# A change to a kernel

A Trainium2 kernel in raw Bass. Each change is traced through the code before it is run; then its result is given, and at the end why.

## The inputs

The reference program's inputs, by name, type and shape:

~~~text
L0_attn_x: float32 [8, 512, 128]
L0_attn_Wq: float32 [128, 1024]
L0_attn_bq: float32 [1024]
L0_attn_Wk: float32 [128, 64]
L0_attn_bk: float32 [64]
L0_attn_Wv: float32 [128, 64]
L0_attn_bv: float32 [64]
L0_attn_Wo: float32 [1024, 128]
L0_attn_bo: float32 [128]
L0_ffn_gate_w: float32 [128, 8]
L0_ffn_gate_b: float32 [8]
L0_ffn_w1: float32 [8, 128, 128]
L0_ffn_b1: float32 [8, 128]
L0_ffn_w2: float32 [8, 128, 128]
L0_ffn_b2: float32 [8, 128]
L0_ffn_w3: float32 [8, 128, 128]
L0_ffn_b3: float32 [8, 128]
~~~

## The kernel

This version passes the check below. Parts that the changes do not touch are left out, as marked.

~~~python
from contextlib import ExitStack
import concourse.bass as bass
from concourse import mybir
F32 = mybir.dt.float32
F32R = mybir.dt.float32r
ALU = mybir.AluOpType
ACT = mybir.ActivationFunctionType
AX = mybir.AxisListType
P = 128
EPS = 1e-5
def wait(engine, semaphore, value):
    if isinstance(value, int) and value <= 0:
# ... lines 13 to 16 left out
def macaron_kernel(nc, x, Wq, bq, Wk, bk, Wv, bv, Wo, bo, gate_w, gate_b, w1, b1, w2, b2, w3, b3, out):
    B, S, D = x.shape
    E = gate_w.shape[1]
    DK = Wk.shape[1]
    H = Wq.shape[1] // DK
    TPB = S // P
    NT = B * TPB
    NCH = H * DK // P
    SLOT = 32
    GROUPS = B // TPB
    QUADS = H // TPB
    HPQ = H // QUADS
    PAIRS = HPQ // 2
    UNITS = PAIRS * TPB
    NQ = B * QUADS
# ... lines 32 to 34 left out
    with ExitStack() as ctx:
        def sb(name, shape, dt=F32):
            return ctx.enter_context(nc.sbuf_tensor(name, shape, dt))
        def sem(name):
            return ctx.enter_context(nc.semaphore(name))
        xs = sb("xs", [P, NT, D])
        ident = sb("ident", [P, P])
# ... lines 42 to 49 left out
        wos = sb("wos", [P, NCH, D])
        R_B1, R_B2, R_B3, R_BQ, R_BO, R_BK, ROWS = 0, E, 2 * E, 3 * E, 3 * E + NCH, 3 * E + NCH + 1, 3 * E + NCH + 2
        bcol = sb("bcol", [P, ROWS])
# ... lines 53 to 73 left out
        US = sb("sum_picksT", [P, 2, PAIRS, 2, S])
# ... lines 75 to 88 left out
        QH, QL = (R[:, TPB * u:TPB * (u + 1), :].rearrange("p (g c) s -> p g c s", g=2) for u in range(2))
        XA = R[:, 2 * TPB:2 * TPB + 2, :]
        KH = R[:, 2 * TPB + 2:2 * TPB + 4, :]
        KL = R[:, 2 * TPB + 4:2 * TPB + 6, :]
        NEG = sb("NEG", [P, P], F32R)
# ... lines 94 to 97 left out
        OT = sb("OT_xnT", [P, NCH, S])
        OZ = sb("OZ", [P, 2, PAIRS, S])
        SZ = sb("SZ", [P, S])
# ... lines 101 to 105 left out
        yT = t2[:, 1, :]
        PT = picksT.rearrange("p u b t -> p (u b t)").rearrange("p (n s) -> p n s", s=S)
        turned = US[:, 1, 0, :, :].rearrange("p h s -> p (h s)")
        indT = turned[:, 0:GROUPS * P].rearrange("p (g t) -> p g t", g=GROUPS)
        wTs = sb("wTs", [P, P])
# ... lines 111 to 118 left out
        MR = sb("MR", [P, 2, PAIRS, S], F32R)
# ... lines 120 to 128 left out
        ring = [pair("ring0"), pair("ring1"), pair("ring2"), pair("ring3")]
# ... lines 130 to 135 left out
        s_wa = sem("attn_weights_loaded")
# ... lines 137 to 160 left out
        s_axn, s_xt, s_xtd, s_xal = sem("a_xn_done"), sem("a_x_turned"), sem("xaT_ready"), sem("xa_low")
        s_kf, s_kh, s_kl = sem("k_filled"), sem("k_high"), sem("k_low")
        s_vf, s_v = sem("v_filled"), sem("v_ready")
        s_qf, s_qh, s_ql = sem("q_filled"), sem("q_high"), sem("q_low")
        s_s, s_max = sem("scores_for_max"), sem("max_done")
        s_mf, s_mt, s_mrow = sem("max_turned"), sem("max_rounded"), sem("max_row_placed")
        s_st, s_exp = sem("scoresT_done"), sem("exp_done")
        s_ua, s_sf, s_sz = sem("exp_added"), sem("sums_filled"), sem("sums_taken")
# ... lines 169 to 175 stand in the diff
        s_nmr = sem("shift_ready")
        s_en, s_et, s_ex = sem("early_xn_done"), sem("early_x_turned"), sem("early_xnT_ready")
        s_u, s_uc = sem("update_added"), sem("update_copied")
        block = ctx.enter_context(nc.Block())
        def ring_table():
            uses, drained_by = {}, []
            def use(name, *drains):
                assert name not in uses
                uses[name] = len(drained_by)
                drained_by.append(drains)
            def slot(name):
                return (uses[name] + 1) % len(ring)
            def wait_drained(engine, name):
                if uses[name] >= len(ring):
                    for semaphore, value in drained_by[uses[name] - len(ring)]:
                        engine.wait_ge(semaphore, value)
            return use, slot, wait_drained
        use0, slot0, wait_drained0 = ring_table()
        use, slot, wait_drained = ring_table()
        def order(g):
            todo = []
            for u in range(UNITS):
                if g + 1 < NQ:
                    todo.append(("max", g + 1, u))
                if g >= 0:
                    todo.append(("scores", g, u))
            return todo
        def use_of(what, g, u):
            use((what, g, u), ((s_max if what == "max" else s_exp), UNITS * g + u + 1))
        def misc(b, i):
            todo = []
            if i == 1 and b + 1 < B:
# ... lines 208 to 215 stand in the diff
        EARLY = {(NQ - 9, 0): [("turn", 0)], (NQ - 9, 1): [("logits", 0), ("turn", 1)], (NQ - 8, 0): [("logits", 1), ("turn", 2)],
                 (NQ - 8, 1): [("logits", 2), ("turn", 3)], (NQ - 7, 0): [("logits", 3)], (NQ - 4, 0): [("probs", 0)],
                 (NQ - 3, 0): [("picks", 0)]}
# ... lines 219 to 221 left out
        EARLY_DRAINS = {"logits": lambda b: (F[1]["lgs_rows"], b + 1), "turn": lambda b: (s_ex, b + 1),
                        "probs": lambda b: (F[1]["wtk_ready"], 1), "picks": lambda b: (F[1]["wT_ready"], 1)}
        def early_bank(g, k, kind):
            return ring[slot(("gate", g, k))][:, 1 if kind == "logits" else 0, :]
        def full_steps(g):
            b, i = g // QUADS, g % QUADS
# ... lines 228 to 230 left out
            if projects(g):
                steps.append("out")
            if (g, 0) in EARLY:
                steps.append("gate0")
            if g == NQ - 1:
                steps.append("first_turns")
            steps += ["turn", "weigh"]
            if (g, 1) in EARLY:
# ... lines 239 to 245 stand in the diff
        def quad_order(g):
            todo = order(g)
            if g == 0:
                todo.insert(2, ("half", 0, 1))
            return todo
        for what, g, u in first_order():
            if what == "q":
                use(("q", g), (s_ql, PAIRS * (g + 1)))
            elif what == "half":
                use(("half", u), (s_mt, u + 1))
            else:
                use_of(what, g, u)
        for g in range(NQ):
            for what, of, u in quad_order(g):
                if what == "half":
                    use(("half", u), (s_mt, u + 1))
                else:
                    use_of(what, of, u)
            b, i = g // QUADS, g % QUADS
            for what in full_steps(g):
                if what == "turn":
                    use(("turn", g), *([(s_sz, g)] if g else []), *([(s_mt, g + 3)] if g + 1 < NQ else []))
                elif what == "weigh":
                    use(("weigh", g), (s_oz, PAIRS * (g + 1)))
                elif what == "q":
                    use(("q", g + 2), (s_ql, PAIRS * (g + 3)))
                elif what in ("gate0", "gate1"):
                    k = int(what[-1])
                    use(("gate", g, k), *(EARLY_DRAINS[kind](nb) for kind, nb in EARLY[g, k]))
# ... lines 275 to 281 stand in the diff
            k = [what for what, _ in misc(g // QUADS, g % QUADS)].index(kind)
            return ring[slot(("misc", g))][:, k, :]
        TAIL = {0: [("reciprocals", NQ - 1), ("turn", 2), ("normal", 3)],
# ... lines 285 to 291 stand in the diff
                8: [("logits", 7), ("largest", 1), ("exp", 1)],
                9: [("invert_sum", 1), ("probs", 1)],
                10: [("turn_probs", 1), ("choose", 0)],
# ... lines 295 to 297 left out
        GATE1 = {0: [("moments", 2), ("root", 2)],
                 1: [("invert", 2), ("normal", 4)],
                 2: [("turn", 4), ("normal", 5)],
                 3: [("turn", 5), ("logits", 4), ("normal", 6)],
                 4: [("turn", 6), ("logits", 5), ("normal", 7)],
                 5: [("turn", 7), ("logits", 6)],
                 6: [("logits", 7), ("largest", 1), ("exp", 1)],
# ... lines 305 to 310 left out
        def unit_steps(f):
# ... lines 312 to 315 left out
            for u in range(NU):
                if u + 2 < NU:
                    steps += [("layer1", u + 2), ("split", u + 2)]
                if u + 1 < NU:
                    steps.append(("layer2", u + 1))
                steps.append(("layer3", u))
                steps += (TAIL if f else GATE1).get(u, [])
            return steps
        def rows_count(f, b):
            return b + 1 if f else b + 1 - TPB
        UNIT_USES = {"layer1": lambda f, u: [(F[f]["h1_ready"], u + 1)], "layer2": lambda f, u: [(F[f]["relu2_done"], 2 * u + 2)],
# ... lines 327 to 333 stand in the diff
        for b in range(0, TPB, 2):
            use0(("turns", b), (F[0]["x_high"], b + 2))
        use0("logits", (F[0]["gate_exp"], 1))
# ... lines 337 to 340 left out
        for kind, arg in unit_steps(0):
            if kind in UNIT_USES:
                use0((kind, arg), *UNIT_USES[kind](0, arg))
        for kind, arg in unit_steps(1):
            if kind in UNIT_USES:
                use(("late", kind, arg), *UNIT_USES[kind](1, arg))
        def unit_pair(f, kind, arg):
            return ring[slot(("late", kind, arg)) if f else slot0((kind, arg))]
# ... lines 349 to 353 left out
        def expert_pair(f, layer, u):
            return unit_pair(f, f"layer{layer}", u)
# ... lines 356 to 359 left out
        PARTS = [slice(0, 2 * TPB), slice(2 * TPB, NT // 2), slice(NT // 2, NT), slice(0, TPB), slice(TPB, 3 * TPB), slice(3 * TPB, NT), slice(0, NT // 2),
                 slice(NT // 2, NT - TPB), slice(NT - TPB, NT)]
        @block.sync
        def _(sp):
            def load_x(b):
                sp.dma_start(xs[:, TPB * b:TPB * (b + 1), :], x[b].rearrange("(p j) d -> p j d", p=P)).then_inc(s_x[b], 16)
            def load_split(k):
                src = Wq if k == 3 else (w1, w2, w3)[k].rearrange("e d o -> d e o")
                dst = wraw[k] if k == 3 else wraw[k].rearrange("p (e o) -> p e o", e=E)
                sp.dma_start(dst, src).then_inc(s_w[k], 16)
# ... lines 370 to 372 left out
            sp.wait_ge(s_zero, 1)
            sp.dma_start(gws[:, 0:E], gate_w).then_inc(s_gb, 16)
            for j in range(TPB):
                sp.dma_start(gbc[SLOT * j:SLOT * j + E, :], gate_b.rearrange("(e c) -> e c", c=1)).then_inc(s_gb, 16)
# ... lines 377 to 380 left out
            load_split(3)
            for c in range(2):
# ... lines 383 to 388 stand in the diff
                             .rearrange("o j p -> (o j p)").partition_broadcast(P)).then_inc(s_wb[e], 16)
            def send_weights(f, g, turned):
                s = F[f]
                sp.wait_ge(s["wT_ready"], g + 1)
                sp.dma_start(wd[g].rearrange("e b j t -> (e b j) t"), turned).then_inc(s["wd_written"], 16)
            def later_weights(f):
                s = F[f]
                for p in range(1, B // 2):
                    for e in range(E):
                        sp.wait_ge(s["l3_drained"], E * (p - 1) + e + 1)
                        if p == GROUPS and e == 0:
                            send_weights(f, 1, GW[f][1]["wT"])
                            sp.wait_ge(s["wd_written"], 16 * 2)
                        load_wb(f, p, e)
            def weights_out():
                send_weights(0, 0, GW[0][0]["wT"])
                sp.wait_ge(F[0]["wd_written"], 16)
# ... lines 406 to 408 left out
            def late_weights():
                sp.wait_ge(F[1]["wd_written"], 16)
                def first(e):
                    sp.wait_ge(s_pv, UNITS * (NQ - 1) + e + 1)
                    sp.wait_ge(s_ua, (TPB - 1) * (PAIRS * (NQ - 1) + e // TPB) + max(e % TPB, 1))
# ... lines 414 to 423 left out
            def place_half(c):
                wait(sp, s_mt, c + 1)
# ... lines 426 to 428 left out
            def place_max_row(g):
                wait(sp, s_mt, g + 2)
# ... lines 431 to 433 left out
            def spread_sums(g):
                wait(sp, s_sz, g + 1)
                wait(sp, s_rc, g)
                for k in range(HPQ):
                    sp.dma_start(zc[16 * k:16 * (k + 1), :], SZ[SLOT * k:SLOT * k + 1, :].rearrange("o (q r) -> o q r", q=16)
                                 ).then_inc(s_zc, 16)
            def send_reciprocals(g):
                wait(sp, s_rc, g + 1)
                sp.dma_start(rzd[g % 2].rearrange("u c (q r) -> (u c q) r", q=16), rc).then_inc(s_rzd, 16)
                wait(sp, s_rzd, 16 * (g + 1))
                wait(sp, s_sc, g - 1)
# ... lines 445 to 447 left out
            def attention():
                sp.wait_ge(s_wl, 4)
                sp.dma_start(wos[:, :, :], Wo.rearrange("(c p) n -> p c n", p=P)).then_inc(s_wo, 16)
# ... lines 451 to 463 left out
            for b in range(B):
                sp.wait_ge(F[1]["x_updated"], b + 1)
                sp.dma_start(out[b].rearrange("(p j) d -> p j d", p=P), xs[:, TPB * b:TPB * (b + 1), :]).then_inc(s_out, 16)
            sp.wait_ge(s_out, 16 * B)
        @block.gpsimd
        def _(pool):
            pool.memset(ident[:, :], 0.0).then_inc(s_id0, 1)
            pool.wait_ge(s_id0, 1)
            pool.affine_select(out=ident[:, :], in_=ident[:, :], compare_op=ALU.not_equal, fill=1.0, base=0,
                               pattern=[[-1, P]], channel_multiplier=1).then_inc(s_id, 1)
            def add_exp(g, c):
                for t in range(1, TPB):
# ... lines 476 to 481 left out
                        first = US[:, g % 2, c, :, :]
                    pool.tensor_tensor(US[:, g % 2, c, :, :], first, PU[:, TPB * c + t, :, :], ALU.add).then_inc(s_ua, 1)
# ... lines 484 to 489 stand in the diff
                    t[:, k, :, :].rearrange("p e o -> p (e o)") for t in (whi, wlo))
                pool.tensor_tensor(lo, wraw[k], hi.bitcast(F32), ALU.subtract).then_inc(s_wl, 1)
# ... lines 492 to 517 left out
            def units(f):
                for stage, arg in unit_steps(f):
                    if stage == "layer2":
                        split2(f, arg)
                    elif stage == "turn":
                        x_low(f, arg)
            def add_update(b):
                pool.wait_ge(s_uc, b)
                xb = xs[:, TPB * b:TPB * (b + 1), :].rearrange("p j d -> p (j d)")
                pool.tensor_tensor(xb, xb, wb1[:, b - 1, :], ALU.add).then_inc(s_u, 1)
            def attention():
# ... lines 529 to 532 left out
                    add_update(b)
                for g in range(NQ):
                    for c in range(PAIRS):
# ... lines 536 to 541 stand in the diff
            weight_low(3)
            attention()
            units(1)
        @block.tensor
        def _(pe):
            def warm(bank, count):
                for _ in range(count):
                    pe.transpose(bank[:, 0:P], ident[:, :], ident[:, :])
# ... lines 550 to 552 left out
            pe.transpose(head_pair("rows")[:, 0, 0:ROWS], brow[:, :], ident[0:ROWS, 0:ROWS]).then_inc(s_bt, 1)
            def product(pair, layer, e, high, low, low_ready=None):
# ... lines 555 to 558 left out
                for k in range(2):
                    if low_ready is not None:
                        pe.wait_ge(*low_ready(k))
                    mm = pe.matmul(pair[:, k, :], whi[:, layer, e, :], low[:, k, :], start=False, stop=True)
                return mm
# ... lines 564 to 594 left out
            def turn_x(f, b, bank):
                s = F[f]
                pe.wait_ge(s["xn_done"], b + 1)
                turn(bank, lambda k: xn[:, b % 2, k, :]).then_inc(s["xn_transposed"], 1)
            def logits(f, b, bank):
# ... lines 600 to 602 left out
            def turn_probs(f, g, bank):
                s = F[f]
                pe.wait_ge(s["probs_ready"], g + 1)
                turn(bank, lambda k: GW[f][g]["prs"][:, P * k:P * (k + 1)]).then_inc(s["probs_transposed"], 1)
            def turn_weights(f, g, bank):
                s = F[f]
                pe.wait_ge(s["wtk_ready"], g + 1)
                pe.transpose(bank, wtk[:, g, :, :].rearrange("p e t -> p (e t)"), ident[:, :]).then_inc(s["picks_transposed"], 1)
            def turn_indicators(bank):
                for g in range(GROUPS):
                    mm = pe.transpose(bank[:, P * g:P * (g + 1)], ind[:, TPB * TPB * g:TPB * TPB * (g + 1), :].rearrange("p t e -> p (t e)"),
                                      ident[:, :])
                return mm
            def head():
# ... lines 617 to 622 left out
                wait_drained0(pe, "logits")
# ... lines 624 to 627 left out
                for e in range(E):
                    mm = pe.matmul(head_pair("rows")[:, 1, e:e + 1], wraw[1][:, P * e:P * (e + 1)], bcol[:, R_B1 + e:R_B1 + e + 1],
                                   start=True, stop=True)
                mm.then_inc(s_b2m, 1)
# ... lines 632 to 639 left out
            def turn(bank, columns):
                for k in range(TPB):
                    mm = pe.transpose(bank[:, P * k:P * (k + 1)], columns(k), ident[:, :])
                return mm
            def early_gate(g, n):
                s = F[1]
                wait_drained(pe, ("gate", g, n))
                for kind, b in EARLY[g, n]:
# ... lines 648 to 651 left out
                    elif kind == "turn":
                        pe.wait_ge(s_en, b + 1)
                        turn(bank, lambda k: xn[:, b % 2, k, :]).then_inc(s_et, 1)
                    elif kind == "probs":
                        pe.wait_ge(s["probs_ready"], 1)
                        turn(bank, lambda k: GW[1][0]["prs"][:, P * k:P * (k + 1)]).then_inc(s["probs_transposed"], 1)
                    else:
                        turn_weights(1, 0, bank[:, 0:P])
            def first_turns():
                s = F[1]
                wait_drained(pe, "first_turns")
                for b in range(2):
                    pe.wait_ge(s["xn_done"], b + 1)
                    turn(ring[slot("first_turns")][:, b, :], lambda k: xn[:, b, k, :]).then_inc(s["xn_transposed"], 1)
            def units(f):
                s = F[f]
                for stage, arg in unit_steps(f):
# ... lines 669 to 674 left out
                    elif stage in UNIT_USES:
                        wait_unit(pe, f, stage, arg)
                        bank, other = (unit_pair(f, stage, arg)[:, k, :] for k in range(2))
                        if stage == "sums":
                            sums(arg, bank)
                        elif stage == "turn":
                            turn_x(f, arg, bank)
                        elif stage == "logits":
# ... lines 683 to 690 stand in the diff
                            turn_weights(f, arg, bank[:, 0:P])
                            turn_indicators(bank[:, P:3 * P]).then_inc(s["picks_transposed"], 1)
                            pe.matmul(other[:, 0:NT * E], ones[:, :], wtk[:, :, :, :].rearrange("p g e t -> p (g e t)"),
                                      start=True, stop=True).then_inc(s["picks_transposed"], 1)
            def update(f):
# ... lines 696 to 698 left out
                pe.transpose(psX[0][:, 0:P], vrep[:, :, :].rearrange("p t e -> p (t e)"), ident[:, :]).then_inc(s["v_transposed"], 1)
# ... lines 700 to 702 left out
            def apply_update(f, b):
# ... lines 704 to 712 left out
                rows = slice(SLOT * (b % TPB), SLOT * (b % TPB + 1))
                pe.matmul(bank[:, :], indT[rows, b // TPB, :], VB[rows].rearrange("p j d -> p (j d)"), start=True, stop=True,
                          tile_position=(rows.start, 0)).then_inc(s["update_done"], 1)
            def x_turn(b, bank):
                pe.wait_ge(s_axn, b + 1)
                for j in range(TPB):
                    mm = pe.transpose(bank[:, P * j:P * (j + 1)], xn[:, 0, j, :], ident[:, :])
                mm.then_inc(s_xt, 1)
# ... lines 721 to 723 left out
            def v_proj(b, bank):
                for j in range(TPB):
                    mm = pe.matmul(bank[:, DK * j:DK * (j + 1)], xaT[:, P * j:P * (j + 1)], wvs[:, :], start=True, stop=True)
                mm.then_inc(s_vf, 1)
            def q_proj(g):
                wait_drained(pe, ("q", g))
                pe.wait_ge(s_xal, g // QUADS + 1)
# ... lines 731 to 738 left out
            def scores_for_max(g, u):
# ... lines 740 to 743 left out
                if u == 0:
                    pe.wait_ge(s_kh, g // QUADS + 1)
                banks = ring[slot(("max", g, u))]
                for par in range(2):
                    rows = slice(DK * par, DK * (par + 1))
                    mm = pe.matmul(banks[:, par, :], QH[rows, g % 2, c, P * j:P * (j + 1)], KH[rows, g // QUADS % 2, :],
                                   start=True, stop=True)
                mm.then_inc(s_s, 1)
            def scores(g, u):
# ... lines 753 to 756 left out
                if u == 0:
                    pe.wait_ge(s_kl, g // QUADS + 1)
# ... lines 759 to 770 left out
                for par, rows in both:
                    mm = pe.matmul(banks[:, par, :], NEG[rows, :], MR[rows, g % 2, c, :], start=False, stop=True)
                mm.then_inc(s_st, 1)
            def sums(g, bank):
                pe.wait_ge(s_ua, (TPB - 1) * PAIRS * (g + 1))
                for par in range(2):
                    for c in range(PAIRS):
                        row = SLOT * (PAIRS * par + c)
                        mm = pe.matmul(bank[row:row + SLOT, :], ones[:, 0:SLOT], US[:, g % 2, c, par, :], start=True, stop=True,
                                       tile_position=(0, row))
                mm.then_inc(s_sf, 1)
            def turn_max(g, bank):
                pe.wait_ge(s_max, UNITS * (g + 1))
                pe.transpose(bank[0:2 * UNITS, 0:P], mx[:, :, :].rearrange("p h u -> p (h u)"), ident[:, :]).then_inc(s_mf, 1)
            def turn_half(c):
                wait_drained(pe, ("half", c))
                pe.wait_ge(s_max, TPB * (c + 1))
                pe.transpose(ring[slot(("half", c))][0:2 * TPB, 1, 0:P], mx0[:, c, :, :].rearrange("p h j -> p (h j)"), ident[:, :]
                             ).then_inc(s_mf, 1)
            def weigh(g, c, t):
                if t == 0:
                    pe.wait_ge(s_v, g // QUADS + 1)
                pe.wait_ge(s_exp, UNITS * g + TPB * c + t + 1)
                for row in range(0, P, SLOT):
                    par, d = row // DK, row % DK
                    mm = pe.matmul(ring[slot(("weigh", g))][row:row + SLOT, c, :], Vn[:, g // QUADS % 2, t, d:d + SLOT],
                                   PU[:, TPB * c + t, par, :], start=(t == 0), stop=(t == TPB - 1), tile_position=(0, row))
                mm.then_inc(s_pv, 1)
            def out_proj(b, bank):
# ... lines 800 to 815 stand in the diff
                x_turn(0, psX[1])
                k_proj(0, psX[0])
                v_proj(0, psX[1])
# ... lines 819 to 822 left out
                pe.wait_ge(s_v, 1)
# ... lines 824 to 830 left out
                for g in range(NQ):
                    b, i = g // QUADS, g % QUADS
# ... lines 833 to 839 left out
                    for step in full_steps(g):
                        if step == "q":
                            q_proj(g + 2)
                            if i == 2 and b + 1 < B:
                                v_proj(b + 1, misc_bank(g, "v"))
                        elif step == "turn":
                            wait_drained(pe, ("turn", g))
                            banks = ring[slot(("turn", g))]
# ... lines 848 to 855 left out
                        elif step == "out":
                            wait_drained(pe, ("out", g))
                            out_proj(b - 1, ring[slot(("out", g))][:, 0, :])
# ... lines 859 to 863 left out
                        else:
                            wait_drained(pe, ("misc", g))
                            if i == 2:
# ... lines 867 to 874 stand in the diff
            attention()
            units(1)
            update(1)
        @block.scalar
        def _(act):
            def relu2(f, u):
# ... lines 881 to 883 left out
                if u == NU - 1:
                    for k in range(2):
                        act.wait_ge(s["h2_ready"], 2 * (u - 1) + k + 1)
                        act.activation(t2[:, k, :], expert_pair(f, 2, u)[:, k, :], ACT.Relu, bias=bcol[:, e:e + 1]
# ... lines 888 to 892 left out
                for k in range(2):
                    wait(act, s["h2_ready"], 2 * (u - 1) + k + 1)
                    act.activation(t2[:, k, :], expert_pair(f, 2, u)[:, k, :], ACT.Relu, bias=bcol[:, e:e + 1]
# ... lines 896 to 905 left out
            def root(k):
                act.wait_ge(s_var, k + 1)
                act.activation(std[:, PARTS[k]], mv[:, PARTS[k], 1], ACT.Sqrt, bias=epsb[:, 0:1]).then_inc(s_std, 1)
# ... lines 909 to 913 left out
            def scaled_probs(f, g):
                s, prs = F[f], GW[f][g]["prs"]
                act.wait_ge(s["sum_inverted"], g + 1)
                act.activation(prs, prs, ACT.Identity, scale=gst[:, g, 2:3]).then_inc(s["probs_ready"], 1)
            def head():
# ... lines 919 to 926 left out
                act.copy(bcol[:, :], head_pair("rows")[:, 0, 0:ROWS]).then_inc(s_bc, 1)
# ... lines 928 to 930 left out
                act.activation(nb1[:, :], bcol[:, R_B1:R_B1 + E], ACT.Identity, scale=-1.0).then_inc(s_nb, 1)
                act.activation(nb3[:, :], bcol[:, R_B3:R_B3 + E], ACT.Identity, scale=-1.0).then_inc(s_nb, 1)
# ... lines 933 to 957 left out
            def logit_rows(f, b, bank):
                s, rows = F[f], slice(SLOT * (b % TPB), SLOT * (b % TPB + 1))
                act.wait_ge(s["logits_done"], b + 1)
                act.activation(GW[f][b // TPB]["lgs"][rows, :], bank[rows, :], ACT.Identity, bias=gbc[rows, 0:1]).then_inc(s["lgs_rows"], 1)
# ... lines 962 to 989 left out
            def early_gate(g, n):
                s = F[1]
                for kind, b in EARLY.get((g, n), []):
# ... lines 993 to 995 left out
                    elif kind == "turn":
# ... lines 997 to 1001 left out
            def units(f):
                s = F[f]
                moments_of = {2: 5, 3: 5, 7: 7} if f else {b: 1 for b in range(TPB, B)}
                for stage, arg in unit_steps(f):
                    if stage == "layer2":
                        relu2(f, arg)
                    elif stage == "sums":
                        take_sums(arg, unit_pair(f, stage, arg)[:, 0, :])
# ... lines 1010 to 1013 left out
                    elif stage == "turn":
                        if f:
                            act.wait_ge(s_sf, NQ)
                            if arg >= TPB + 2:
                                act.wait_ge(s["x_low"], arg - TPB + 1)
# ... lines 1019 to 1026 stand in the diff
                        gate_exp(f, arg)
                    elif stage == "probs":
                        scaled_probs(f, arg)
                    elif stage == "picks":
                        bank = unit_pair(f, stage, arg)[:, 0, :]
# ... lines 1032 to 1038 left out
            def k_high(b, bank):
                act.wait_ge(s_kf, b + 1)
                act.activation(KH[:, b % 2, :], bank, ACT.Identity, bias=bcol[:, R_BK:R_BK + 1]).then_inc(s_kh, 1)
            def q_high(g):
                for c in range(PAIRS):
                    act.wait_ge(s_qf, PAIRS * g + c + 1)
                    k = R_BQ + PAIRS * (g % QUADS) + c
                    act.activation(QH[:, g % 2, c, :], ring[slot(("q", g))][:, c, :], ACT.Identity, bias=bcol[:, k:k + 1]
                                   ).then_inc(s_qh, 1)
            def exponent(g, u):
# ... lines 1049 to 1054 left out
                act.activation(PU[:, u, :, :], ring[slot(("scores", g, u))][:, :, :], ACT.Exp, scale=SCALE).then_inc(s_exp, 1)
            def take_sums(g, bank):
                act.wait_ge(s_sf, g + 1)
                wait(act, s_zc, 16 * HPQ * g)
                act.copy(SZ[:, :], bank).then_inc(s_sz, 1)
            def take_pair(g, c):
# ... lines 1061 to 1071 stand in the diff
            def attention():
                act.activation(gst[:, 1, 3:4], epsb[:, 0:1], ACT.Sqrt)
                copy_update(1)
# ... lines 1075 to 1088 left out
                for g in range(NQ):
                    b, i = g // QUADS, g % QUADS
                    for u in range(UNITS):
                        exponent(g, u)
                    if i == 2 and b + 1 < B:
                        k_high(b + 1, misc_bank(g, "k"))
                    if g + 2 < NQ:
# ... lines 1096 to 1103 stand in the diff
                            act.wait_ge(F[1]["xn_transposed"], b2 + 1)
                            act.copy(xh[:, b2, :], ring[slot("first_turns")][:, b2, :]).then_inc(F[1]["x_high"], 1)
                    if g:
                        take_sums(g - 1, ring[slot(("turn", g))][:, 0, :])
# ... lines 1108 to 1134 left out
        def _(dve):
# ... lines 1136 to 1185 left out
            def head():
# ... lines 1187 to 1203 left out
                dve.tensor_reduce(mask[:, :], ident[:, :].rearrange("p (b j e) -> p j b e", b=TPB, j=TPB), AX.XY, ALU.add).then_inc(s_mask, 1)
# ... lines 1205 to 1209 left out
                dve.tensor_scalar(gst[:, 0, 0:1], peak, gbc[:, 0:1], None, ALU.add).then_inc(s["largest"], 1)
# ... lines 1211 to 1276 left out
            def choose_late(f, part, bank):
# ... lines 1278 to 1284 left out
                elif part == 1:
                    first_of_equals(ta, oh1)
                    choice_link(dve.scalar_tensor_tensor(out=tb, in0=oh1, scalar=-2.0, in1=pt, op0=ALU.mult, op1=ALU.add))
                elif part == 2:
                    largest_prob(tb, ta)
                else:
                    first_of_equals(ta, tb)
                    choice_link(dve.tensor_tensor(by_batch(ind[:, t, :]), by_column(oh1), by_column(tb), ALU.add))
                    dve.tensor_tensor(by_expert(wtk[:, 1, :, :]), by_batch(ind[:, t, :]), by_column(pt), ALU.mult).then_inc(s["wtk_ready"], 1)
            def units(f):
                s = F[f]
                for stage, arg in unit_steps(f):
# ... lines 1297 to 1301 left out
                        reduce3(f, arg)
                    elif stage == "reciprocals":
                        scale(arg - 1)
# ... lines 1305 to 1312 stand in the diff
                        dve.wait_ge(s_stats, 9 if f else 3)
                        moments(arg)
# ... lines 1315 to 1320 left out
                    elif stage == "choose":
                        choose_late(f, arg, unit_pair(f, "turn_probs", 1)[:, 0, :])
                    elif stage == "picks":
                        dve.wait_ge(s["picks_transposed"], 4)
                        dve.tensor_reduce(wsum[:, :], unit_pair(f, stage, arg)[:, 1, 0:NT * E].rearrange("p (g e t) -> p e g t", g=GROUPS, e=E),
                                          AX.XY, ALU.add).then_inc(s["wsum_done"], 1)
                        dve.wait_ge(s["wsum_done"], 1)
                        dve.scalar_tensor_tensor(out=hv[:, :], in0=bcol[:, R_B3:R_B3 + E], scalar=0.5, in1=wsum[:, :], op0=ALU.mult,
                                                 op1=ALU.mult).then_inc(s["hv_ready"], 1)
            def update(f):
                s = F[f]
                dve.wait_ge(s["l3_drained"], NU + 1)
                dve.tensor_reduce(vv[:, :], vacc[:, :, :], AX.X, ALU.add).then_inc(s["v_chain"], 1)
# ... lines 1334 to 1336 left out
                dve.scalar_tensor_tensor(out=vrep, in0=vv[:, :].unsqueeze(1).to_broadcast(tiles), scalar=0.5,
                                         in1=hv[:, :].unsqueeze(1).to_broadcast(tiles), op0=ALU.mult, op1=ALU.add).then_inc(s["v_ready"], 1)
# ... lines 1339 to 1343 left out
                for b in range(1 if f == 0 else B):
                    dve.wait_ge(s["update_done"], b + 1)
                    xb = xs[:, TPB * b:TPB * (b + 1), :].rearrange("p j d -> p (j d)")
                    dve.tensor_tensor(xb, xb, update_banks[b % len(update_banks)][:, :], ALU.add).then_inc(s["x_updated"], 1)
            def k_low(b, bank):
                dve.wait_ge(s_kh, b + 1)
                dve.scalar_tensor_tensor(out=KL[:, b % 2, :], in0=bank, scalar=bcol[:, R_BK:R_BK + 1],
                                         in1=KH[:, b % 2, :].bitcast(F32), op0=ALU.add, op1=ALU.subtract).then_inc(s_kl, 1)
            def v_bias(b, bank):
                dve.wait_ge(s_vf, b + 1)
                dve.tensor_tensor(Vn[:, b % 2], bank[:, 0:TPB * DK].rearrange("p (j d) -> p j d", j=TPB),
                                  bvb[:, :].unsqueeze(1).to_broadcast([P, TPB, DK]), ALU.add).then_inc(s_v, 1)
            def q_low(g):
                for c in range(PAIRS):
                    dve.wait_ge(s_qh, PAIRS * g + c + 1)
                    k = R_BQ + PAIRS * (g % QUADS) + c
                    dve.scalar_tensor_tensor(out=QL[:, g % 2, c, :], in0=ring[slot(("q", g))][:, c, :], scalar=bcol[:, k:k + 1],
                                             in1=QH[:, g % 2, c, :].bitcast(F32), op0=ALU.add, op1=ALU.subtract
                                             ).then_inc(s_ql, 1)
            def row_max(g, u):
                dve.wait_ge(s_s, UNITS * g + u + 1)
                dve.tensor_reduce(mx[:, :, u] if g else mx0[:, u // TPB, :, u % TPB], ring[slot(("max", g, u))][:, :, :], AX.X, ALU.max).then_inc(s_max, 1)
            def half_turned(c):
                dve.wait_ge(s_mf, c + 1)
                wait(dve, s_mrow, 32 * c)
                dve.tensor_copy(mT[0:2 * TPB, :], ring[slot(("half", c))][0:2 * TPB, 1, 0:P]).then_inc(s_mt, 1)
# ... lines 1370 to 1373 left out
            def reciprocals(g):
                dve.wait_ge(s_zc, 16 * HPQ * (g + 1))
                wait(dve, s_rzd, 16 * g)
                dve.reciprocal(rc, zc).then_inc(s_rc, 1)
            def scale(g):
                i = g % QUADS
                dve.wait_ge(s_rzb, 32 * (g + 1))
                dve.wait_ge(s_oz, PAIRS * (g + 1))
                if i == 0:
                    wait(dve, s_op, g // QUADS)
# ... lines 1384 to 1394 stand in the diff
                    ins.then_inc(s_stats, 1)
            def attention():
# ... lines 1397 to 1420 left out
                for g in range(NQ):
                    b, i = g // QUADS, g % QUADS
# ... lines 1423 to 1425 left out
                    if i == 2 and b + 1 < B:
                        k_low(b + 1, misc_bank(g, "k"))
                    if g + 2 < NQ:
                        q_low(g + 2)
                    if i == 2 and b + 1 < B:
                        v_bias(b + 1, misc_bank(g, "v"))
                    if g + 1 < NQ:
                        max_turned(g + 1, ring[slot(("turn", g))][:, 1, :])
# ... lines 1434 to 1437 left out
                        ins.then_inc(s_stats, 1)
                    elif g == 1:
# ... lines 1440 to 1449 stand in the diff
                                              ALU.subtract).then_inc(F[1]["x_low"], 1)
                    if g >= 2:
# ... lines 1452 to 1463 left out
                        invert(6)
                    elif g == PROBS0:
# ... lines 1466 to 1473 stand in the diff
            attention()
            units(1)
# ... lines 1476 to 1479 left out
def kernel(**inputs):
# ... lines 1481 to 1486 left out
    for name in _INS:
        a = _np.ascontiguousarray(inputs[name])
        arrays[f"in_{name}"] = a
        args.append(nc.dram_tensor(f"in_{name}", a.shape, _mybir.dt.from_np(a.dtype), kind="ExternalInput").ap())
    shape = inputs["L0_attn_x"].shape
    args.append(nc.dram_tensor("out_0", shape, _mybir.dt.float32, kind="ExternalOutput").ap())
# ... lines 1493 to 1495 left out
~~~

## The check

Each version is built for the chip and then run in the instruction-level simulator with its race detector on. The run must end, and the outputs must be finite and agree with the reference within bounds. A version can fail by a data race, a semaphore race, a deadlock, NaN or inf, wrong values, a read of memory that it has not written, or a refusal by the build. The simulator fills memory that was never written with NaN and refuses most reads of bytes that still belong to an earlier tile. The race detector takes semaphore waits and drains, with what follows from them, as order. Queue order serves between TensorE's matmuls and transposes, except in the row-tile case below; on another engine it does not order a compute instruction's write after an earlier compute instruction's read, whatever the distance. It also counts as data races, when nothing orders them, two engines on one PSUM bank and 32-partition quadrant, reads included; two matmuls from different row tiles of one tiling mode into one bank and quadrant; and two Pool instructions in which different Q7 cores both read or both write the same 16 partitions, the cores being counted from each operand's start partition. A wait on an engine's compute instruction covers its earlier compute instructions. Most reads of SBUF or PSUM bytes last written under another tensor's name are refused, padding included.

## Change 1, to the kernel above

~~~diff
--- before.py
+++ after.py
@@ -169,7 +169,7 @@
         s_pv, s_oz = sem("pv_done"), sem("pair_taken")
         s_zc, s_rc, s_rzd, s_rzb = sem("sums_spread"), sem("reciprocals"), sem("reciprocals_written"), sem("reciprocals_back")
         s_sc = sem("quad_scaled")
-        s_op, s_yb, s_yt, s_ya = sem("out_projected"), sem("y_biased"), sem("y_turned"), sem("y_added")
+        s_op, s_xb, s_ya = sem("out_projected"), sem("x_biased"), sem("y_added")
         s_out = sem("out_written")
         s_mask = sem("mask_ready")
         s_neg = sem("minus_ones_placed")
@@ -208,8 +208,6 @@
                 todo.append(("x_turn", b + 1))
             if i == 2 and b + 1 < B:
                 todo += [("k", b + 1), ("v", b + 1)]
-            if i == 3 and b:
-                todo.append(("y_back", b - 1))
             return todo
         def projects(g):
             return g % QUADS == 2 and g // QUADS > 0
@@ -239,7 +237,7 @@
                 steps.append("gate1")
             return steps
         MISC_DRAINS = {"x_turn": lambda b: (s_xtd, b + 1), "k": lambda b: (s_kl, b + 1),
-                       "v": lambda b: (s_v, b + 1), "y_back": lambda b: (s_ya, b + 1)}
+                       "v": lambda b: (s_v, b + 1)}
         def first_order():
             return ([("q", 0, 0)] + [("max", 0, u) for u in range(TPB)] + [("q", 1, 0), ("max", 0, TPB), ("half", 0, 0)] +
                     [("max", 0, u) for u in range(TPB + 1, UNITS)])
@@ -275,7 +273,7 @@
                 elif what == "first_turns":
                     use("first_turns", (F[1]["x_low"], 2))
                 elif what == "out":
-                    use(("out", g), (s_yb, b))
+                    use(("out", g), (s_ya, b))
                 else:
                     use(("misc", g), *(MISC_DRAINS[kind](nb) for kind, nb in misc(b, i)))
         def misc_bank(g, kind):
@@ -285,7 +283,7 @@
                 1: [("turn", 3), ("normal", 4)],
                 2: [("scale", NQ - 1), ("turn", 4), ("normal", 5)],
                 3: [("out", B - 1), ("turn", 5), ("logits", 4), ("normal", 6)],
-                4: [("y_back", B - 1), ("turn", 6), ("logits", 5)],
+                4: [("add_y", B - 1), ("turn", 6), ("logits", 5)],
                 5: [("moments", 8), ("logits", 6), ("root", 8)],
                 6: [("invert", 8), ("normal", 7)],
                 7: [("turn", 7)],
@@ -327,7 +325,7 @@
                      "layer3": lambda f, u: [(F[f]["l3_drained"], u + 1)], "sums": lambda f, g: [(s_sz, NQ)],
                      "turn": lambda f, b: [(F[f]["x_high"], b + 1)],
                      "logits": lambda f, b: [(F[f]["lgs_rows"], rows_count(f, b))],
-                     "out": lambda f, b: [(s_yb, B)], "y_back": lambda f, b: [(s_ya, B)],
+                     "out": lambda f, b: [(s_ya, B)],
                      "turn_probs": lambda f, g: [(F[f]["probs_taken"], 1)],
                      "picks": lambda f, g: [(F[f]["wT_ready"], 2), (F[f]["ind_taken"], 1), (F[f]["wsum_done"], 1)]}
         use0("rows", (s_bc, 1), (s_b2, 1))
@@ -383,6 +381,7 @@
                 sp.dma_start(wks[:, DK * c:DK * (c + 1)], Wk).then_inc(s_wa, 16)
             sp.dma_start(wvs[:, :], Wv).then_inc(s_wa, 16)
             sp.dma_start(bvb[:, :], bv.partition_broadcast(P)).then_inc(s_wa, 16)
+            sp.dma_start(wTs[:, :], bo.partition_broadcast(P)).then_inc(s_wa, 16)
             def load_wb(f, p, e):
                 half = slice(2 * (p % 2), 2 * (p % 2) + 2)
                 sp.dma_start(PU[:, e, :, :].rearrange("p h s -> p (h s)"), wd[p // 2, e, half, :, :]
@@ -484,6 +483,12 @@
             def xa_low(b):
                 pool.wait_ge(s_xtd, b + 1)
                 pool.tensor_tensor(XA[:, 1, :], xaT, XA[:, 0, :].bitcast(F32), ALU.subtract).then_inc(s_xal, 1)
+            def add_bias(b):
+                if b == 0:
+                    pool.wait_ge(s_wa, 16 * 5)
+                pool.wait_ge(s_axn, b + 1)
+                xb = xs[:, TPB * b:TPB * (b + 1), :]
+                pool.tensor_tensor(xb, xb, wTs[:, :].unsqueeze(1).to_broadcast([P, TPB, D]), ALU.add).then_inc(s_xb, 1)
             def weight_low(k):
                 pool.wait_ge(s_wh, k + 1)
                 hi, lo = (wqhi[:, :], wqlo[:, :]) if k == 3 else (
@@ -536,6 +541,8 @@
                         add_exp(g, c)
                     if g % QUADS == 1 and g // QUADS + 1 < B:
                         xa_low(g // QUADS + 1)
+                    if g % QUADS == 2:
+                        add_bias(g // QUADS)
             minus_ones()
             head()
             units(0)
@@ -683,8 +690,6 @@
                             logits(f, arg, bank)
                         elif stage == "out":
                             out_proj(arg, bank)
-                        elif stage == "y_back":
-                            y_back(arg, bank, SZ[:, :])
                         elif stage == "turn_probs":
                             turn_probs(f, arg, bank)
                         elif stage == "picks":
@@ -800,16 +805,13 @@
                 if b == 0:
                     pe.wait_ge(s_wo, 16)
                 pe.wait_ge(s_sc, QUADS * (b + 1))
-                for c in range(NCH):
-                    mm = pe.matmul(bank, wos[:, c, :], OT[:, c, :], start=(c == 0), stop=(c == NCH - 1))
+                for j in range(TPB):
+                    tokens = slice(P * j, P * (j + 1))
+                    for c in range(NCH):
+                        mm = pe.matmul(bank[:, tokens], OT[:, c, tokens], wos[:, c, :], start=(c == 0), stop=(c == NCH - 1))
                 mm.then_inc(s_op, 1)
-            def y_back(b, bank, turned=yT):
-                pe.wait_ge(s_yb, b + 1)
-                for j in range(TPB):
-                    mm = pe.transpose(bank[:, P * j:P * (j + 1)], turned[:, P * j:P * (j + 1)], ident[:, :])
-                mm.then_inc(s_yt, 1)
             def attention():
-                pe.wait_ge(s_wa, 16 * 4)
+                pe.wait_ge(s_wa, 16 * 5)
                 apply_update(0, B - 2)
                 apply_update(0, B - 1)
                 warm(psX[1], 16)
@@ -867,8 +869,6 @@
                                 k_proj(b + 1, misc_bank(g, "k"))
                             if i == 1 and b + 1 < B:
                                 x_turn(b + 1, misc_bank(g, "x_turn"))
-                            if i == 3:
-                                y_back(b - 1, misc_bank(g, "y_back"))
             head()
             units(0)
             update(0)
@@ -1019,8 +1019,6 @@
                         take_x(f, arg, unit_pair(f, stage, arg)[:, 0, :])
                     elif stage == "logits":
                         logit_rows(f, arg, unit_pair(f, stage, arg)[:, 0, :])
-                    elif stage == "out":
-                        y_bias(arg, unit_pair(f, stage, arg)[:, 0, :], SZ[:, :])
                     elif stage == "root":
                         root(arg)
                     elif stage == "exp":
@@ -1061,11 +1059,6 @@
                 act.wait_ge(s_pv, UNITS * g + TPB * (c + 1))
                 wait(act, s_sc, g - 1)
                 act.copy(OZ[:, g % 2, c, :], ring[slot(("weigh", g))][:, c, :]).then_inc(s_oz, 1)
-            def y_bias(b, bank, turned=yT):
-                act.wait_ge(s_op, b + 1)
-                if b == B - 1:
-                    act.wait_ge(s_zc, 16 * HPQ * NQ)
-                act.activation(turned, bank, ACT.Identity, bias=bcol[:, R_BO:R_BO + 1]).then_inc(s_yb, 1)
             def copy_update(b):
                 act.wait_ge(F[0]["update_done"], b + 1)
                 act.copy(wb1[:, b - 1, :], update_banks[b % len(update_banks)][:, :]).then_inc(s_uc, 1)
@@ -1096,8 +1089,6 @@
                         q_high(g + 2)
                     if i == 1 and b + 1 < B:
                         x_turned(b + 1, misc_bank(g, "x_turn"))
-                    if projects(g):
-                        y_bias(b - 1, ring[slot(("out", g))][:, 0, :])
                     early_gate(g, 0)
                     if g == NQ - 1:
                         for b2 in range(2):
@@ -1305,8 +1296,8 @@
                         reciprocals(arg)
                     elif stage == "scale":
                         scale(arg)
-                    elif stage == "y_back":
-                        add_y(arg, unit_pair(f, stage, arg)[:, 0, :])
+                    elif stage == "add_y":
+                        add_y(arg, unit_pair(f, "out", arg)[:, 0, :])
                         dve.wait_ge(s_ya, B)
                         tile_stats(arg).then_inc(s_stats, 1)
                     elif stage == "moments":
@@ -1384,11 +1375,11 @@
                 dve.tensor_tensor(OT[:, PAIRS * i:PAIRS * (i + 1), :], OZ[:, g % 2, :, :], rzb[:, g % 2, :, :], ALU.mult
                                   ).then_inc(s_sc, 1)
             def add_y(b, bank):
-                dve.wait_ge(s_yt, b + 1)
+                dve.wait_ge(s_op, b + 1)
+                dve.wait_ge(s_xb, b + 1)
                 xb = xs[:, TPB * b:TPB * (b + 1), :]
                 dve.tensor_tensor(xb, xb, bank.rearrange("p (j d) -> p j d", j=TPB), ALU.add).then_inc(s_ya, 1)
-            def take_y(b, bank):
-                add_y(b, bank)
+            def stats_of_y(b):
                 dve.wait_ge(s_ya, b + 1)
                 ins = tile_stats(b)
                 if b in (TPB - 1, B - 2):
@@ -1440,10 +1431,11 @@
                         dve.wait_ge(s_stats, 6)
                         moments(5)
                         invert(5)
+                    if projects(g):
+                        add_y(b - 1, ring[slot(("out", g))][:, 0, :])
                     if g == CHOICE0:
                         choose_first(1, ring[slot(("gate", g, 0))])
                     if g == NQ - 1:
-                        take_y(b - 1, misc_bank(g, "y_back"))
                         for b2 in range(2):
                             dve.wait_ge(F[1]["x_high"], b2 + 1)
                             dve.tensor_tensor(xl[:, b2, :], ring[slot("first_turns")][:, b2, :], xh[:, b2, :].bitcast(F32),
@@ -1466,8 +1458,8 @@
                         inverted_sum(1, 0)
                     elif g == NQ - 1:
                         invert(7)
-                    if i == 3 and b and g < NQ - 1:
-                        take_y(b - 1, misc_bank(g, "y_back"))
+                    if projects(g):
+                        stats_of_y(b - 1)
             head()
             units(0)
             update(0)
~~~

### Trace

1. Hunks in order.
- Semaphores: `s_yb`, `s_yt` go; `s_xb` comes.
- `misc` loses `y_back` at i == 3, and `MISC_DRAINS` loses its entry.
- The in-loop `("out", g)` drain becomes `(s_ya, b)`.
- `TAIL[4]`: `y_back` becomes `add_y`.
- `UNIT_USES`: `out` drains on `(s_ya, B)`, and `y_back` goes.
- Sync: `bo` is broadcast into `wTs`, `s_wa` +16.
- Pool: `add_bias` adds `wTs` to `xs`, called at g % QUADS == 2.
- TensorE: the `y_back` branches go; `out_proj` writes tokens on partitions; the `s_wa` wait is 80.
- ScalarE: `y_bias` goes from the loop and from the tail.
- VectorE: the tail's `add_y` reads the `out` bank; `add_y` waits on `s_op` and `s_xb`; `add_y` and `stats_of_y` sit under `projects(g)`.

2. Sizes. The code's `SLOT` = 32 rows for each of TPB and HPQ groups and the four-way partition tiles give TPB = 4. `GROUPS` = 2 gives B = 8. The i == 3 case gives QUADS = 4, so NQ = 32, PAIRS = 2, UNITS = 8, NCH = 8. The ring has four pairs.

3. `out_proj` operands. The stationary operand is `OT[:, c, tokens]`, [128, 128]; the moving one is `wos[:, c, :]`, [128, 128]; the output is 128 columns of the bank at columns 0, 128, 256, 384. Does `start=True` at j = 1 harm j = 0? The Trainium skill's PSUM page says that the first-matmul flag clears written bits over the bank, not data. Group j = 0 has finished its eight matmuls by then and accumulates no more, so the four sequential groups are sound. The result has tokens on partitions, as `xs` does.

4. The bias add. `wTs` is [128, 128] and receives `bo` on every partition. The `s_wa` count is 2 + 1 + 1 + 1 = 5 DMAs, or 80, which both printed waits use. Pool waits for `s_axn` b + 1 before changing `xs`, and `add_y` waits for `s_xb` b + 1, so the two additions to a block are ordered. Whether another writer uses `wTs` before g = 30 is in lines left out (the weight buffers of `GW`); that stays unsettled.

5. The attention loop's `out` slot. At g = 6, b = 1, the use drains on `s_ya` ≥ 1. After `out` come `turn`, `weigh`, then the next quad's `max` and `scores`. With `out` = n, the user of the same pair is n + 4 = the first `scores` of g = 7. VectorE reaches `add_y(0)` after `max_turned(7)`, whose bank is n + 1. Nothing that VectorE needs before it lies at n + 4 or later, so there is no cycle. `s_op` needs `s_sc` ≥ 4, from `scale(3)`, which precedes `add_y(0)`. At g = 30 the same holds with `s_ya` ≥ 7. The `misc` use at i == 3 is gone from both the list and the TensorE branch.

6. The tail's `out` slot needs its own count. `unit_steps(1)` emits for each u: `layer1` u + 2, `split` u + 2, `layer2` u + 1, `layer3` u, then `TAIL[u]`. For u = 3 the tail entries are `("out", B - 1), ("turn", 5), ("logits", 4), ("normal", 6)`. For u = 4 the list goes `layer1` 6, `split` 6, `layer2` 5, `layer3` 4, then `("add_y", B - 1), ("turn", 6), ("logits", 5)`. `split`, `normal` and `add_y` are not keys of `UNIT_USES`, so they take no ring pair.

7. Ring numbers: `out` n, `turn` 5 n + 1, `logits` 4 n + 2, `layer1` 6 n + 3, `layer2` 5 n + 4, `layer3` 4 n + 5. `wait_drained` makes use n + 4 wait on `drained_by[n]`. So TensorE's `layer2` 5 waits for `(s_ya, 8)`.

8. Who raises `s_ya` to 8? Only `add_y(7)`, on VectorE. In its `units`, stage `add_y` of `TAIL[4]` comes after stage `layer3` 4. The visible tail of that branch chain calls `reduce3(f, arg)`, the layer-3 stage's handler by name and by `l3_drained` as its drain. Does VectorE get past it? Layer 3 of unit 4 is issued on TensorE at n + 5, after `layer2` 5 on the same in-order queue. The Trainium skill's TensorE page says that matmuls stay in program order; a wait at `layer2` 5 therefore holds `layer3` 4.

9. The cycle closes: TensorE `layer2` 5 waits for `s_ya` = 8; `add_y(7)` stands behind `reduce3(1, 4)` on VectorE; `reduce3(1, 4)` needs the product of `layer3` 4; that product stands behind `layer2` 5. Could the parent have had it? There `out` drained on `(s_yb, B)`, raised by ScalarE's `y_bias` at stage `out`, before any stage of u = 4. That release was free of `layer3` 4. The parent's `y_back` came after `layer3` 4, at n + 6, with `s_ya` awaited only at n + 10. The new drain has moved one stage later than the ring allows.

10. Could a hidden line loosen this? `reduce3`'s body is left out, and so is `wait_unit`. A lag of a unit inside `reduce3` would break the cycle, but it takes the stage's own argument, and the last unit has no trailing call visible after the loop. In `layer1` 6 at n + 3, the drain is that of n - 1, `layer3` 3, which is reached normally.

11. Weighing. The possible trouble at `wTs` depends on unseen lines. The ring cycle does not depend on timing: ring length 4 and the printed step order force it, given that `reduce3` waits for its own unit. The forecast is that the run stops in the second `units` around unit 4, with TensorE waiting for `s_ya` = 8 and VectorE waiting for unit 4's third layer.

Verdict before the run: it deadlocks (chance of passing: 7 in 100).

### Result

The version deadlocked.

~~~text
DeadlockException: Deadlock detected!
simulate(): machine quiescent with 30 timeline(s) still parked — deadlock:
  core 0 I-11747: parked on SemWait { wait: SyncWait { sync_type: semaphore, id: 181, ant_name: Some("f1_l2_done"), wait_mode: sem_ge_imm, wait_value: Some(6), wait_reg: None }, receive_overhead_ns: 4 }
  core 0 I-13739: parked on SemWait { wait: SyncWait { sync_type: semaphore, id: 182, ant_name: Some("f1_l3_done"), wait_mode: sem_ge_imm, wait_value: Some(5), wait_reg: None }, receive_overhead_ns: 7 }
  core 0 I-1528: parked on SemWait { wait: SyncWait { sync_type: semaphore, id: 187, ant_name: Some("f1_h2_high"), wait_mode: sem_ge_imm, wait_value: Some(11), wait_reg: None }, receive_overhead_ns: 35 }
[cut]
~~~

## Trying a fix

Steps 6 to 9 found it. `f1_l2_done` ≥ 6 is `layer2` 5, held behind `s_ya` = 8; `f1_l3_done` ≥ 5 is unit 4's third layer; `f1_h2_high` ≥ 11 is unit 5's split, 2 * 5 + 1. The message is cut before TensorE's own wait. `add_y` must precede `layer3` 4.

~~~diff
--- before.py
+++ after.py
@@ -283,6 +283,6 @@
                 1: [("turn", 3), ("normal", 4)],
                 2: [("scale", NQ - 1), ("turn", 4), ("normal", 5)],
-                3: [("out", B - 1), ("turn", 5), ("logits", 4), ("normal", 6)],
-                4: [("add_y", B - 1), ("turn", 6), ("logits", 5)],
+                3: [("out", B - 1), ("add_y", B - 1), ("turn", 5), ("logits", 4), ("normal", 6)],
+                4: [("turn", 6), ("logits", 5)],
                 5: [("moments", 8), ("logits", 6), ("root", 8)],
                 6: [("invert", 8), ("normal", 7)],
~~~

VectorE now reaches `add_y(7)` right after `out`, needing only `s_op` = 8 and `s_xb` = 8; `scale(31)` stands in `TAIL[2]`, so neither waits for unit 4. `add_y` takes no ring pair, so the numbering stays, and `s_stats` still reaches 9 before `moments` 8. The main risk is hidden by the deadlock: `wTs` has to hold `bo` until g = 30, while left-out lines likely write gate weights there. That could give a race or wrong values. Chance of passing: 56 in 100.

The patched version passed the check.

The run confirms that the patch cures the deadlock; the patched version was not run on a chip. It keeps the change and gives up `split` 6 and `layer3` 4 ahead of `add_y(7)` in VectorE's stage order. "`add_y` must precede `layer3` 4" holds for the printed order of ring uses; with `out` placed after `logits` 4 in `TAIL[3]`, its slot's next user would be `turn` 6, which comes after `layer3` 4. The forecast's worry about `wTs` was a guess at left-out lines, and this run shows no fault there.

## Why change 1 failed

The rule comes from the code's `wait_drained`: a use of the ring waits for the drains of the use four places before it, so a release may not depend on work queued at or behind that wait. Before the change, ScalarE's `y_bias` gave the release at stage `out`. A chip would be harmed too: the Trainium skill's page "Debugging Trainium Hangs" lists unsatisfiable waits as a cause of hangs (not run).

The trace in hindsight. The trace's forecast was right. Steps 6 to 9 decided it, and the counts n + 4 and n + 5 hold on recount.

Step 5 has a slip: "At g = 30 the same holds". There `order(31)` adds no `max`, so n + 4 is the second `scores` of g = 31, not the first. `add_y` still needs nothing at or past it.

Steps 8 to 10 took it, without its body, that `reduce3` waits for its own unit; the parked `f1_l3_done` ≥ 5 supports that. Step 4 left the other users of `wTs` open. The patched version keeps that load and passed, so the check found no fault there.

To carry over. When a ring slot's release moves, or the order or number of the uses changes, count the uses up to the slot's next user. Then check that neither the releasing stage nor any stage before it on its engine needs work queued at or behind that user.
